# A change to a kernel

A Trainium2 kernel in raw Bass. Each change is traced through the code before it is run; then its result is given, and at the end why.

## The inputs

From the reference program:

~~~python
kernel_name = 'mk_vit_tower_d1_tok_img1024_r4_0273de'
~~~

The reference program's inputs, by name, type and shape:

~~~text
x: float32 [8, 256, 256, 1]
L0_tok_Wa: float32 [1024, 1]
L0_tok_ba: float32 [1]
L0_tok_Wd1: float32 [3072, 3]
L0_tok_bd1: float32 [3]
L0_tok_Wd2: float32 [12288, 3]
L0_tok_bd2: float32 [3]
L0_tok_Wd3: float32 [49152, 3]
L0_tok_bd3: float32 [3]
L0_attn_W_in: float32 [1024, 256]
L0_attn_conv_w: float32 [512, 1, 4]
L0_attn_conv_b: float32 [512]
L0_attn_W_x: float32 [544, 512]
L0_attn_W_dt: float32 [512, 512]
L0_attn_b_dt: float32 [512]
L0_attn_A_log: float32 [512, 16]
L0_attn_D: float32 [512]
L0_attn_W_out: float32 [256, 512]
L0_ffn_w1: float32 [1024, 256]
L0_ffn_b1: float32 [1024]
L0_ffn_w2: float32 [256, 1024]
L0_ffn_b2: float32 [256]
~~~

## The kernel

This version passes the check below. Parts that the changes do not touch are left out, as marked.

~~~python
from contextlib import ExitStack
import numpy as np
import concourse.bass as bass
from concourse import mybir
P = 128
SETS = 2
IMG = 4
SIDE = 256
ROWS = 8
RB = SIDE // ROWS
TOK = IMG * SIDE
NTOK = SETS * TOK
INNER = 512
MT = INNER // P
KT = SIDE // P
STATE = 16
GRP = 2 * SIDE
GROUPS = NTOK // GRP
GPS = TOK // GRP
HID = 1024
HT = HID // P
BANK = 512
EPS = 1e-5
MAGIC = 12582912.0
HALF = ROWS // 2
PAIR = 2 * GRP
CAP = 20.0
NLOG = 12
QCHUNK = 256
QCHUNKS = NTOK // QCHUNK
P_CONVW, P_CONVB, P_BDT, P_D, P_B1, P_GATE = 0, 16, 20, 24, 28, 36
P_COLS = P_GATE + NLOG
def build(nc, x, wa, wd3, wd2, wd1, w_in_t, w_x, w_dt_t, w_out_t, w1_t, w2_t, params, b2_rep, out):
# ... lines 34 to 37 left out
    AX = mybir.AxisListType
    ADD, SUB, MUL, MAX, MIN = ALU.add, ALU.subtract, ALU.mult, ALU.max, ALU.min
    ctx = ExitStack()
    with ctx:
        def sb(name, cols, dt=fp32):
            return ctx.enter_context(nc.sbuf_tensor(name, [P, cols], dt))
        def sem(name):
            return ctx.enter_context(nc.semaphore(name))
# ... lines 46 to 52 stand in the diff
        fold = sb("fold", MT * INNER)
        gw = sb("gw", MT * 64)
        woutT = sb("woutT", MT * SIDE)
        w1q = sb("w1q", KT * HID, bf16)
# ... lines 57 to 64 stand in the diff
        ones_blk = sb("ones_blk", P)
        one_row = sb("one_row", P)
        small = sb("small", 480)
        ps = ctx.enter_context(nc.psum_tensor("ps", [P, 8 * BANK], fp32))
        def bank(n):
            return ps[:, n * BANK:(n + 1) * BANK]
        X0, DZ, GB, OB = 0, (4, 5, 2, 3), 6, 7
        LAST = (0, 1, GB, OB) + DZ
        cursor = [0]
        def cut(n):
# ... lines 75 to 81 stand in the diff
        ex9 = cut(NLOG)
        sm3 = cut(4)
        k3 = cut(4)
        gain = cut(NLOG)
        ngain = cut(NLOG)
# ... lines 87 to 98 left out
        s_w = cut(2)
        inv_w = cut(2)
# ... lines 101 to 106 left out
        s_2 = cut(1)
        magic = cut(1)
        cap = cut(1)
        def tile(n, cols=2048):
# ... lines 111 to 113 left out
        silz = tile(3)
        dtb = [tile(4), tile(5)]
        rec = [tile(6), tile(7)]
        wx_raw = tile(8)
        wdt_raw = tile(9)
        w1_raw = tile(10)
# ... lines 120 to 138 stand in the diff
        b2_loaded = sem("b2_loaded")
        out_stored = sem("out_stored")
# ... lines 141 to 143 left out
        dve_step = sem("dve_step")
        fold_summed = sem("fold_summed")
        fold_ready = sem("fold_ready")
        dots_done = sem("dots_done")
        logits_summed = sem("logits_summed")
        logits_centred = sem("logits_centred")
        gate_exp_done = sem("gate_exp_done")
# ... lines 151 to 156 left out
        xn_turned = sem("xn_turned")
# ... lines 158 to 163 left out
        silz_ready = sem("silz_ready")
# ... lines 165 to 174 left out
        y_ready = sem("y_ready")
        mixed = sem("mixed")
# ... lines 177 to 180 left out
        amax_spread = sem("amax_spread")
        scale_read = sem("scale_read")
# ... lines 183 to 189 stand in the diff
        up_ready = sem("up_ready")
        gelu_done = sem("gelu_done")
        h_shifted = sem("h_shifted")
# ... lines 193 to 203 stand in the diff
                  .then_inc(wa_loaded, 16)
            for l, src in ((2, wd1), (1, wd2), (0, wd3)):
                dst = WD[l][0]
                v = src.rearrange("(k g n) o -> g k (n o)", k=3, g=RB)
                for b in range(IMG):
                    sp.dma_start(dst[b * RB:(b + 1) * RB, :].rearrange("p (k n) -> p k n", k=3), v)\
                      .then_inc(wd_loaded[l], 16)
            sp.dma_start(wx_raw.rearrange("p (m n) -> p m n", m=MT),
# ... lines 212 to 223 stand in the diff
                         w2_t.rearrange("(k p) n -> p k n", p=P)).then_inc(wffn_loaded, 16)
# ... lines 225 to 236 stand in the diff
            pool.wait_ge(pool_step, 1)
            pool.affine_select(out=ident[:, :], in_=ident[:, :], compare_op=ALU.not_equal, fill=1.0,
                               base=0, pattern=[[-1, P]], channel_multiplier=1).then_inc(ident_ready, 1)
            steps = [1]
            def link(ins):
# ... lines 242 to 247 stand in the diff
                    hs = slice(h * HALF, (h + 1) * HALF)
                    pool.tensor_tensor(out=rstd[:, hs], in0=ve[:, hs], in1=mhalf[:, hs], op=ALU.pow)\
                        .then_inc(rstd_ready, 1)
                    pool.wait_ge(rstd_ready, 2 * n + h + 1)
# ... lines 252 to 267 left out
            def gate_outputs(g):
                for m in range(MT):
                    pool.wait_ge(state_out, MT * g + m + 1)
                    if m % 2 == 0:
                        pool.wait_ge(silz_ready, 2 * g + m // 2 + 1)
                    if m == 0 and g == GPS:
                        pool.wait_ge(mixed, ROWS)
                    cm = slice(m * GRP, (m + 1) * GRP)
                    yo = y[:, m * TOK:(m + 1) * TOK].rearrange("p (r b g) -> p b g r", r=ROWS, b=IMG)
                    yo = yo[:, 2 * (g % GPS):2 * (g % GPS) + 2]
                    pool.tensor_tensor(out=yo, in0=rec[g % 2][:, cm].rearrange("p (b g r) -> p b g r", b=2, r=ROWS),
# ... lines 279 to 285 stand in the diff
            deviations(1)
            spread_gate(1, 0)
# ... lines 288 to 296 left out
            spread_gate(3, 0)
            spread_gate(3, 1)
# ... lines 299 to 315 stand in the diff
                                                lhsT=wbc[:, c * INNER + it * P:c * INNER + (it + 1) * P],
# ... lines 317 to 325 stand in the diff
                if j % 2:
                    pe.wait_ge(xn_tail, j // 2 + 1)
                for k in range(KT):
                    for r in range(HALF):
                        at = ((j % 2) * HALF + r) * SIDE + k * P
                        last = nc.tensor.transpose(bank(banks[k])[:, r * P:(r + 1) * P],
                                                   xn[:, at:at + P], ident[:, :])
                last.then_inc(xn_turned, 1)
            def project(part, g, m):
                n = MT * g + m
                if part == 0 and n >= 2:
                    pe.wait_ge(conv_done, n - 1)
                if part == 1 and (g >= 1 or m >= 2):
                    pe.wait_ge(dt_done, n + 1)
                for k in range(KT):
                    c = k * 2 * INNER + part * INNER + m * P
                    last = nc.tensor.matmul(bank(X0 + m % 2 if part == 0 else DZ[m]), lhsT=winT[:, c:c + P],
                                            rhs=xnT[:, k * NTOK + g * GRP:k * NTOK + (g + 1) * GRP],
                                            start=k == 0, stop=k == KT - 1)
                last.then_inc((xp_ready, z_ready)[part], 1)
            def gate_rows(g):
# ... lines 347 to 353 left out
                last.then_inc(gate_summed, 1)
            def time_step(g, m):
                if m % 2 == 0 and (g or m == 0):
                    pe.wait_ge(silz_ready, 2 * (g if g else 1) - 1 + m // 2)
                for k in range(MT):
                    last = nc.tensor.matmul(bank(DZ[m]), lhsT=fold[:, k * INNER + m * P:k * INNER + (m + 1) * P],
                                            rhs=xcv[g % 2][:, k * GRP:(k + 1) * GRP],
                                            start=k == 0, stop=k == MT - 1)
                last.then_inc(u_ready, 1)
            def mix_tile(n, m, b):
                at = m * TOK + (n % ROWS) * P
                return nc.tensor.matmul(bank(b)[:, 0:SIDE], lhsT=y[:, at:at + P],
                                        rhs=woutT[:, m * SIDE:(m + 1) * SIDE],
                                        start=m == 0, stop=m == MT - 1)
            def group(g):
                nxt = g + 1 < GROUPS
                same_set = nxt and g % GPS == 0
                if nxt and g != GPS - 1:
# ... lines 372 to 379 stand in the diff
                time_step(g, 1)
                if same_set:
# ... lines 382 to 385 left out
                if g % GPS == GPS - 1:
                    pe.wait_ge(gate_ready, g + 1)
# ... lines 388 to 395 stand in the diff
                    project(1, g, 0)
                    pe.wait_ge(xnT_ready, 8)
# ... lines 398 to 407 left out
            def turn_maxima(n, cols, b):
                pe.wait_ge(amax_ready, n + 1)
                for c in range(cols):
                    last = nc.tensor.transpose(bank(b)[0:1, c * P:(c + 1) * P], amax[:, c:c + 1], ident[:, :])
                last.then_inc(amax_turned, 1)
            def spread_maximum(n, cols, b):
                pe.wait_ge(row_ready, n + 1)
                nc.tensor.matmul(bank(b)[:, 256:256 + cols], lhsT=one_row[0:1, :], rhs=row[0:1, 0:cols],
# ... lines 416 to 438 stand in the diff
            pe.wait_ge(conv_done, MT * GROUPS)
            for r in range(ROWS):
                if r >= 3:
                    pe.wait_ge(h2_done, r - 2)
                for m in range(MT):
# ... lines 444 to 459 stand in the diff
            turn(7, (4, 5))
            turn_maxima(1, 1, X0)
# ... lines 462 to 464 left out
            for c in range(NTOK // TOK):
                for m in range(HT):
# ... lines 467 to 471 left out
                    for half in range(2):
                        if m == 0:
                            pe.wait_ge(xq_ready, 2 * c + half + 1)
                        at = c * TOK + half * BANK
                        for k in range(KT):
                            last = nc.tensor.matmul(bank(2 * (n % 4) + half),
                                                    lhsT=w1q[:, k * HID + m * P:k * HID + (m + 1) * P],
                                                    rhs=xq[:, k * NTOK + at:k * NTOK + at + BANK],
                                                    start=k == 0, stop=k == KT - 1)
                    last.then_inc(up_ready, 1)
# ... lines 482 to 499 stand in the diff
            A = nc.scalar.activation
            steps = [0]
            def link(ins):
# ... lines 503 to 511 stand in the diff
                    act.wait_ge(xn_turned, 2 * n)
                s = n % SETS
                for r in range(HALF, HALF + 2):
                    at = s * 2048 + r * SIDE
                    last = A(xn[:, r * SIDE:(r + 1) * SIDE], img[:, at:at + SIDE], ACT.Identity,
                             scale=rstd[:, r:r + 1], bias=nmr[:, r:r + 1])
                last.then_inc(xn_back, 1)
            def take_turned(j, banks, quantise=False):
                act.wait_ge(xn_turned, j + 1)
                for k in range(KT):
                    src = bank(banks[k]).rearrange("p (r n) -> p r n", r=HALF)
                    if j < 2 * SETS:
                        s, r0 = j // 2, (j % 2) * HALF
                        at = k * NTOK + s * TOK
                        dst = xnT[:, at:at + TOK].rearrange("p (n r) -> p r n", r=ROWS)[:, r0:r0 + HALF]
                    else:
                        at = k * NTOK + (j - 2 * SETS) * HALF * P
                        dst = xnT[:, at:at + BANK].rearrange("p (r n) -> p r n", r=HALF)
                    if quantise:
                        last = A(dst, src, ACT.Identity, scale=inv_x, bias=magic)
                    else:
                        A(dst, src, ACT.Copy).then_inc(xnT_ready, 1)
                if quantise:
                    last.then_inc(x_shifted, 1)
            def last_tap(g, m):
                act.wait_ge(xp_ready, MT * g + m + 1)
                if g >= 1 and m == 0:
                    act.wait_ge(xcv_ready, 2 * g)
                A(conv[:, m * GRP:(m + 1) * GRP], bank(X0 + m % 2), ACT.Identity,
                  scale=par[:, P_CONVW + 4 * m + 3:P_CONVW + 4 * m + 4],
                  bias=par[:, P_CONVB + m:P_CONVB + m + 1]).then_inc(tap_ready, 1)
# ... lines 543 to 555 left out
            def silu_z(g, p):
                act.wait_ge(z_ready, MT * g + 2 * p + 2)
                if g >= 1 and p == 0:
                    act.wait_ge(y_ready, MT * g)
                b = DZ[2 * p]
                A(silz[:, p * PAIR:(p + 1) * PAIR], ps[:, b * BANK:(b + 2) * BANK], ACT.Silu)\
                    .then_inc(silz_ready, 1)
            def gate_sigmoid(g):
# ... lines 564 to 569 left out
                A(v, v, ACT.Exp, scale=-1.0).then_inc(gate_ready, 1)
            def decay(g, m, n):
# ... lines 572 to 575 left out
                A(t, t, ACT.Exp, scale=-1.0).then_inc(alpha_ready, n)
            def group(g):
                nxt = g + 1 < GROUPS
                same_set = nxt and g % GPS == 0
                crossing = g % GPS == GPS - 1
                if nxt and not crossing:
                    last_tap(g + 1, 0)
                    last_tap(g + 1, 1)
                gate_sigmoid(g)
# ... lines 585 to 592 stand in the diff
                if crossing:
                    take_turned(g + 1, (X0, X0 + 1))
# ... lines 595 to 597 left out
                soft_plus(g, 2)
                if crossing:
# ... lines 600 to 605 stand in the diff
                    last_tap(g + 1, 1)
                if nxt:
# ... lines 608 to 610 left out
                if crossing and nxt:
                    last_tap(g + 1, 2)
                    last_tap(g + 1, 3)
# ... lines 614 to 637 stand in the diff
            nc.scalar.preload_act_table_set("natural_log_exp_and_others")
            group(0)
            group(1)
            group(2)
            act.wait_ge(w_scale_ready, 1)
            for i, raw in enumerate((w1_raw, w2_raw)):
                A(raw, raw, ACT.Identity, scale=inv_w[:, i:i + 1], bias=magic).then_inc(w_shifted, 1)
            group(3)
            norm_back(3)
            act.wait_ge(scale_ready, 1)
# ... lines 648 to 655 left out
            act.wait_ge(scale_ready, 2)
            act.wait_ge(gelu_done, 2 * HT)
            hv = hid.rearrange("p (k n) -> p k n", k=HT)
            for c in range(1, QCHUNKS):
                t = hv[:, :, c * QCHUNK:(c + 1) * QCHUNK]
                A(t, t, ACT.Identity, scale=inv_h, bias=magic).then_inc(h_shifted, 1)
        @block.vector
        def _(dve):
            V = nc.vector
            steps = [0]
            def step(ins):
                ins.then_inc(dve_step, 1)
                steps[0] += 1
                return steps[0]
            def link(ins):
                dve.wait_ge(dve_step, step(ins))
            def constants():
                link(V.memset(gates[0:STATE, 0:128], 0.0))
                link(V.memset(ones_blk[:, :], 0.0))
                for b in range(IMG):
                    step(V.memset(ones_blk[b * RB:(b + 1) * RB, b * RB:(b + 1) * RB], 1.0))
# ... lines 677 to 753 stand in the diff
                    hi = lh[:, 2 * n:4 * n].rearrange("p (r two w) -> p two r w", two=2, w=cols)
                    vs = step(V.tensor_scalar(v, v, gain[:, g + 1:g + 2], None, MUL))
                    step(V.scalar_tensor_tensor(lo[:, 0], h, gain[:, g:g + 1], a, MUL, ADD))
                    step(V.scalar_tensor_tensor(lo[:, 1], h, ngain[:, g:g + 1], a, MUL, ADD))
# ... lines 758 to 764 stand in the diff
            def slot_stats(s, r):
                at = s * 2048 + r * SIDE
                return step(V.bn_stats(stats[:, 6 * r:6 * r + 6], img[:, at:at + SIDE]))
            def variances(n, h, last):
                dve.wait_ge(dve_step, last)
                for r in range(h * HALF, (h + 1) * HALF):
                    last = step(V.bn_aggr(mv[:, 2 * r:2 * r + 2], stats[:, 6 * r:6 * r + 6]))
                dve.wait_ge(dve_step, last)
                V.tensor_scalar(ve[:, h * HALF:(h + 1) * HALF],
                                mv.rearrange("p (r c) -> p c r", c=2)[:, 1, h * HALF:(h + 1) * HALF],
                                EPS, None, ADD).then_inc(var_ready, 1)
            def norm(n):
                s = n % SETS
                def slots(a, b, done):
                    for r in range(a, b):
                        at = s * 2048 + r * SIDE
                        ins = V.tensor_scalar(xn[:, r * SIDE:(r + 1) * SIDE], img[:, at:at + SIDE],
                                              mv[:, 2 * r:2 * r + 1], rstd[:, r:r + 1], SUB, MUL)
                    ins.then_inc(done, 1)
                if n >= 1:
                    dve.wait_ge(xn_turned, 2 * n)
                    dve.wait_ge(xn_back, n)
                dve.wait_ge(rstd_ready, 2 * n + 1)
                slots(0, HALF, xn_front)
                dve.wait_ge(rstd_ready, 2 * n + 2)
                V.scalar_tensor_tensor(nmr[:, HALF:], mv.rearrange("p (r c) -> p c r", c=2)[:, 0, HALF:], -1.0,
                                       rstd[:, HALF:], MUL, MUL).then_inc(norm_ready, 1)
                slots(HALF + 2, ROWS, xn_tail)
# ... lines 793 to 828 left out
            def add_mixed(n, banks):
                s = n % SETS
                for r in range(ROWS):
# ... lines 832 to 834 left out
                    V.tensor_tensor(t, t, bank(banks[r])[:, 0:SIDE], SUB).then_inc(h2_done, 1)
# ... lines 836 to 842 left out
            def row_maximum(n, cols, b):
                dve.wait_ge(amax_turned, n + 1)
                V.tensor_reduce(row[0:1, 0:cols], bank(b)[0:1, 0:cols * P].rearrange("p (c n) -> p c n", c=cols),
                                AX.X, MAX).then_inc(row_ready, 1)
            def scales(n, cols, b, scale, inv):
                dve.wait_ge(amax_spread, n + 1)
                V.tensor_scalar(scale, bank(b)[:, 256:256 + cols], 1e-6, 1.0 / 127.0, MAX, MUL)\
                    .then_inc(scale_read, 1)
                dve.wait_ge(scale_read, n + 1)
                return V.reciprocal(inv, scale)
            def statistics(s):
                for h in range(2):
                    for r in range(h * HALF, (h + 1) * HALF):
                        last = slot_stats(s, r)
# ... lines 857 to 893 stand in the diff
            time_step(1, 1)
            time_step(1, 2)
# ... lines 896 to 909 left out
            convolve(3, 3)
# ... lines 911 to 918 stand in the diff
            for i, (raw, q) in enumerate(((w1_raw, w1q), (w2_raw, w2q))):
                dve.wait_ge(w_shifted, i + 1)
                V.tensor_scalar(q[:, :], raw, MAGIC, None, SUB).then_inc(wq_ready, 1)
# ... lines 922 to 929 left out
            recur(3, 3, 1)
# ... lines 931 to 950 stand in the diff
            step(V.tensor_reduce(amax_x[:, 2:3], xn[:, 0:HALF * SIDE], AX.X, MAX, apply_absolute_value=True))
# ... lines 952 to 954 left out
            V.tensor_reduce(amax[:, 0:1], amax_x, AX.X, MAX).then_inc(amax_ready, 1)
# ... lines 956 to 958 left out
            V.tensor_scalar(b1s, par[:, P_B1:P_B1 + HT], s_1, None, MUL).then_inc(scale_ready, 1)
            dve.wait_ge(xnT_ready, 12)
            for c in range(4):
                if c < 2:
# ... lines 963 to 965 left out
                    dve.wait_ge(dve_step, st)
# ... lines 967 to 971 left out
                ins.then_inc(xq_ready, 1)
# ... lines 973 to 977 left out
            dve.wait_ge(dve_step, st)
            V.tensor_reduce(amax[:, 0:1], amax_h, AX.X, MAX).then_inc(amax_ready, 1)
            row_maximum(2, 1, 0)
            link(scales(2, 1, 0, s_h, inv_h))
            V.tensor_tensor(s_2, s_h, s_w[:, 1:2], MUL).then_inc(scale_ready, 1)
            dve.wait_ge(scale_ready, 2)
            hv = hid.rearrange("p (k n) -> p k n", k=HT)
# ... lines 985 to 990 stand in the diff
                c0 = slice(t * P, (t + 1) * P)
                link(V.tensor_scalar(hv[:, :, c0], hv[:, :, c0], inv_h, MAGIC, MUL, ADD))
                V.tensor_scalar(qv[:, :, c0], hv[:, :, c0], MAGIC, None, SUB).then_inc(hq_ready, 1)
            for c in range(1, QCHUNKS):
                dve.wait_ge(h_shifted, c)
                c0 = slice(c * QCHUNK, (c + 1) * QCHUNK)
                V.tensor_scalar(qv[:, :, c0], hv[:, :, c0], MAGIC, None, SUB).then_inc(hq_ready, 1)
# ... lines 998 to 1030 left out
~~~

## The check

Each version is built for the chip and then run in the instruction-level simulator with its race detector on. The run must end, and the outputs must be finite and agree with the reference within bounds. A version can fail by a data race, a semaphore race, a deadlock, NaN or inf, wrong values, a read of memory that it has not written, or a refusal by the build. The simulator fills memory that was never written with NaN and refuses most reads of bytes that still belong to an earlier tile.

## Change 1, to the kernel above

~~~diff
--- before.py
+++ after.py
@@ -46,7 +46,7 @@
         img = sb("img", SETS * ROWS * SIDE)
         arena = sb("arena", 24576)
         wd_buf = sb("wd_buf", 6144)
-        coef = sb("coef", 2688)
+        coefs = [sb(f"coef{i}", 2688) for i in range(SETS)]
         lh = sb("lh", 2048)
         xnT = sb("xnT", KT * NTOK)
         winT = sb("winT", KT * 2 * INNER)
@@ -57,8 +57,6 @@
         w2q = sb("w2q", HT * SIDE, bf16)
         gates = sb("gates", 2 * GRP)
         gate_row = sb("gate_row", GRP)
-        b2_parts = sb("b2_parts", SIDE, bf16)
-        ones_bf = sb("ones_bf", P, bf16)
         par = sb("par", P_COLS)
         b2s = sb("b2s", SIDE)
         ident = sb("ident", P)
@@ -75,7 +73,6 @@
             cursor[0] += n
             return small[:, cursor[0] - n:cursor[0]]
         acc10 = cut(NLOG)
-        lsc = cut(NLOG)
         lg = cut(NLOG)
         lgm = cut(NLOG)
         mx3 = cut(4)
@@ -120,19 +117,21 @@
         w2_raw = tile(11)
         hid = arena[:, 0:HT * NTOK]
         hidq = arena[:, HT * NTOK:HT * NTOK * 3 // 2].bitcast(bf16)
-        wbc = xnT[0:STATE, 0:2 * INNER]
+        wbc = silz[0:STATE, 0:2 * INNER]
         y = wd_buf[:, 0:MT * TOK]
         xq = wd_buf[:, MT * TOK:].bitcast(bf16)
         xn = lh
         WD = [(wd_buf[:, 0:4608], 4, 128), (wd_buf[:, 4608:5760], 2, 64), (wd_buf[:, 5760:6048], 1, 32)]
         wa_sb = wd_buf[:, 6048:6080]
-        C = [coef[:, 0:2048], coef[:, 2048:2560], coef[:, 2560:2688]]
+        C = [(c[:, 0:2048], c[:, 2048:2560], c[:, 2560:2688]) for c in coefs]
         x_loaded0 = sem("x_loaded0")
+        x_loaded0b = sem("x_loaded0b")
         x_loaded1 = sem("x_loaded1")
         wa_loaded = sem("wa_loaded")
         wd_loaded = [sem(f"wd_loaded{l}") for l in range(3)]
         par_loaded = sem("par_loaded")
         wx_loaded = sem("wx_loaded")
+        wbc_loaded = sem("wbc_loaded")
         win_loaded = sem("win_loaded")
         wout_loaded = sem("wout_loaded")
         wffn_loaded = sem("wffn_loaded")
@@ -183,7 +182,8 @@
         w_scale_ready = sem("w_scale_ready")
         w_shifted = sem("w_shifted")
         wq_ready = sem("wq_ready")
-        b2_ready = sem("b2_ready")
+        b2_added = sem("b2_added")
+        analysed = sem("analysed")
         scale_ready = sem("scale_ready")
         x_shifted = sem("x_shifted")
         xq_ready = sem("xq_ready")
@@ -193,11 +193,11 @@
         hq_ready = sem("hq_ready")
         down_ready = sem("down_ready")
         out_ready = sem("out_ready")
-        x_loaded = (x_loaded0, x_loaded1)
         block = ctx.enter_context(nc.Block())
         @block.sync
         def _(sp):
-            sp.dma_start(img[:, 0:2048], x[0, :, :]).then_inc(x_loaded0, 16)
+            sp.dma_start(img[:, 0:1024], x[0, :, 0:1024]).then_inc(x_loaded0, 16)
+            sp.dma_start(img[:, 1024:2048], x[0, :, 1024:2048]).then_inc(x_loaded0b, 16)
             sp.dma_start(par[:, :], params[:, :]).then_inc(par_loaded, 16)
             for b in range(IMG):
                 sp.dma_start(wa_sb[b * RB:(b + 1) * RB, :], wa.rearrange("(g n) o -> g (n o)", g=RB))\
@@ -212,12 +212,12 @@
                          w_x[2 * STATE:, :].rearrange("(m p) n -> p m n", p=P)).then_inc(wx_loaded, 16)
             sp.dma_start(wdt_raw.rearrange("p (m n) -> p m n", m=MT),
                          w_dt_t.rearrange("(m p) n -> p m n", p=P)).then_inc(wx_loaded, 16)
+            sp.dma_start(img[:, 2048:4096], x[1, :, :]).then_inc(x_loaded1, 16)
             for c in range(2):
                 sp.dma_start(wbc[:, c * INNER:(c + 1) * INNER],
-                             w_x[c * STATE:(c + 1) * STATE, :]).then_inc(wx_loaded, 16)
+                             w_x[c * STATE:(c + 1) * STATE, :]).then_inc(wbc_loaded, 16)
             sp.dma_start(winT[:, :].rearrange("p (k n) -> p k n", k=KT),
                          w_in_t.rearrange("(k p) n -> p k n", p=P)).then_inc(win_loaded, 16)
-            sp.dma_start(img[:, 2048:4096], x[1, :, :]).then_inc(x_loaded1, 16)
             sp.dma_start(w1_raw.rearrange("p (k n) -> p k n", k=KT),
                          w1_t.rearrange("(k p) n -> p k n", p=P)).then_inc(wffn_loaded, 16)
             sp.dma_start(w2_raw.rearrange("p (k n) -> p k n", k=HT),
@@ -225,12 +225,13 @@
             sp.dma_start(woutT[:, :].rearrange("p (m n) -> p m n", m=MT),
                          w_out_t.rearrange("(m p) n -> p m n", p=P)).then_inc(wout_loaded, 16)
             sp.dma_start(b2s[:, :], b2_rep[:, :]).then_inc(b2_loaded, 16)
-            for c in range(QCHUNKS):
-                sp.wait_ge(out_ready, 2 * (c + 1))
-                s, r = divmod(2 * c, ROWS)
-                sp.dma_start(out[s, :, r * SIDE:(r + 2) * SIDE],
-                             img[:, s * 2048 + r * SIDE:s * 2048 + (r + 2) * SIDE]).then_inc(out_stored, 16)
-            sp.wait_ge(out_stored, 16 * QCHUNKS)
+            tiles = [(2 * c, 2) for c in range(QCHUNKS - 1)] + [(2 * QCHUNKS - 2, 1), (2 * QCHUNKS - 1, 1)]
+            for t, n in tiles:
+                sp.wait_ge(out_ready, t + n)
+                s, r = divmod(t, ROWS)
+                sp.dma_start(out[s, :, r * SIDE:(r + n) * SIDE],
+                             img[:, t * SIDE:(t + n) * SIDE]).then_inc(out_stored, 16)
+            sp.wait_ge(out_stored, 16 * len(tiles))
         @block.gpsimd
         def _(pool):
             pool.memset(ident[:, :], 0.0).then_inc(pool_step, 1)
@@ -242,6 +243,30 @@
                 ins.then_inc(pool_step, 1)
                 steps[0] += 1
                 pool.wait_ge(pool_step, steps[0])
+            def analyse():
+                tmp = rec[0]
+                pool.wait_ge(x_loaded1, 16)
+                for l in range(3):
+                    rows, cols = WD[l][1], WD[l][2]
+                    n = 2 * rows * cols
+                    src = C[1][l - 1][:, 0:4 * rows * cols] if l else img[:, 2048:4096]
+                    v = src.rearrange("p (n two) -> p two n", two=2)
+                    link(pool.tensor_tensor(out=tmp[:, 0:n], in0=v[:, 0], in1=v[:, 1], op=ADD))
+                    link(pool.tensor_tensor(out=tmp[:, n:2 * n], in0=v[:, 0], in1=v[:, 1], op=SUB))
+                    v = tmp[:, 0:2 * n].rearrange("p (q r two w) -> p two q r w", q=2, two=2, w=cols)
+                    c = C[1][l].rearrange("p (q t r w) -> p t q r w", q=2, t=2, w=cols)
+                    link(pool.tensor_tensor(out=c[:, 0], in0=v[:, 0], in1=v[:, 1], op=ADD))
+                    pool.tensor_tensor(out=c[:, 1], in0=v[:, 0], in1=v[:, 1], op=SUB).then_inc(analysed, 1)
+                    pool.wait_ge(analysed, l + 1)
+                    if l == 0:
+                        deviations(0)
+            def add_bias():
+                pool.wait_ge(b2_loaded, 16)
+                pool.wait_ge(scale_ready, 2)
+                link(pool.tensor_tensor(out=b2s[:, :], in0=b2s[:, :], in1=s_2.broadcast_to([P, SIDE]), op=MUL))
+                for t in range(SETS * ROWS):
+                    h = img[:, t * SIDE:(t + 1) * SIDE]
+                    pool.tensor_tensor(out=h, in0=h, in1=b2s[:, :], op=ADD).then_inc(b2_added, 1)
             def deviations(n):
                 for h in range(2):
                     pool.wait_ge(var_ready, 2 * n + h + 1)
@@ -279,7 +304,7 @@
                                        in1=silz[:, cm].rearrange("p (b g r) -> p b g r", b=2, r=ROWS),
                                        op=MUL).then_inc(y_ready, 1)
                     pool.wait_ge(y_ready, MT * g + m + 1)
-            deviations(0)
+            analyse()
             spread_gate(0, 0)
             spread_gate(0, 1)
             gate_inputs(0)
@@ -299,17 +324,19 @@
             gate_inputs(3)
             gate_outputs(3)
             deviations(3)
+            add_bias()
         @block.tensor
         def _(pe):
-            def fold_weights():
-                pe.wait_ge(wx_loaded, 4 * 16)
-                for it in range(MT):
-                    for ot in range(MT):
-                        last = nc.tensor.matmul(bank(it),
-                                                lhsT=wx_raw[:, ot * INNER + it * P:ot * INNER + (it + 1) * P],
-                                                rhs=wdt_raw[:, ot * INNER:(ot + 1) * INNER],
-                                                start=ot == 0, stop=ot == MT - 1)
-                    last.then_inc(fold_summed, 1)
+            def fold_weights(it):
+                pe.wait_ge(wx_loaded, 2 * 16)
+                for ot in range(MT):
+                    last = nc.tensor.matmul(bank(it),
+                                            lhsT=wx_raw[:, ot * INNER + it * P:ot * INNER + (it + 1) * P],
+                                            rhs=wdt_raw[:, ot * INNER:(ot + 1) * INNER],
+                                            start=ot == 0, stop=ot == MT - 1)
+                last.then_inc(fold_summed, 1)
+            def fold_means():
+                pe.wait_ge(wbc_loaded, 2 * 16)
                 for it in range(MT):
                     for c in range(2):
                         last = nc.tensor.matmul(bank(DZ[0])[:, it * 64:(it + 1) * 64],
@@ -317,9 +344,9 @@
                                                 rhs=gates[0:STATE, c * 64:(c + 1) * 64],
                                                 start=c == 0, stop=c == 1)
                 last.then_inc(fold_summed, 1)
-            def gate_logits(s):
-                pe.wait_ge(dots_done, s + 1)
-                nc.tensor.matmul(bank(OB)[:, 0:NLOG], lhsT=ones_blk[:, :], rhs=acc10,
+            def gate_logits(n, a, b):
+                pe.wait_ge(dots_done, n + 1)
+                nc.tensor.matmul(bank(OB)[:, 3 * a:3 * b], lhsT=ones_blk[:, :], rhs=acc10[:, 3 * a:3 * b],
                                  start=True, stop=True).then_inc(logits_summed, 1)
             def turn(j, banks):
                 pe.wait_ge((xn_front, xn_back)[j % 2], j // 2 + 1)
@@ -372,8 +399,6 @@
                     project(0, g + 1, 0)
                     project(0, g + 1, 1)
                 gate_rows(g)
-                if g == 0:
-                    gate_logits(1)
                 time_step(g, 0)
                 if same_set:
                     project(0, g + 1, 2)
@@ -388,8 +413,13 @@
                     turn(g + 2, (OB, GB))
                 if g == GPS:
                     turn_maxima(0, 2, OB)
+                if not nxt:
+                    project(1, g, 0)
+                    project(1, g, 1)
                 time_step(g, 3)
-                if g == 0:
+                if g == GPS:
+                    spread_maximum(0, 2, OB)
+                if g == 0 or not nxt:
                     project(1, g, 2)
                     project(1, g, 3)
                 elif g == GPS - 1:
@@ -416,23 +446,30 @@
                                  start=True, stop=True).then_inc(amax_spread, 1)
             pe.wait_ge(consts_ready, 1)
             pe.wait_ge(ident_ready, 1)
-            gate_logits(0)
-            fold_weights()
+            gate_logits(0, 0, 3)
+            fold_weights(0)
+            gate_logits(1, 3, 4)
+            fold_weights(1)
+            fold_weights(2)
             pe.wait_ge(fold_ready, 2)
             turn(0, (0, 1))
-            pe.wait_ge(fold_ready, MT)
-            turn(1, (2, 3))
+            fold_weights(3)
+            pe.wait_ge(fold_ready, 3)
+            turn(1, (2, 5))
+            fold_means()
             pe.wait_ge(win_loaded, 16)
             pe.wait_ge(xnT_ready, 4)
-            for m in range(MT):
-                project(0, 0, m)
+            project(0, 0, 0)
+            project(0, 0, 1)
+            gate_logits(2, 0, 4)
+            project(0, 0, 2)
+            project(0, 0, 3)
             pe.wait_ge(fold_ready, MT + 1)
             project(1, 0, 0)
             project(1, 0, 1)
             group(0)
             group(1)
             group(2)
-            spread_maximum(0, 2, OB)
             pe.wait_ge(wout_loaded, 16)
             pe.wait_ge(y_ready, MT * GPS)
             pe.wait_ge(scale_read, 1)
@@ -444,16 +481,18 @@
                     last = mix_tile(r, m, (OB, X0, X0 + 1)[r % 3])
                 last.then_inc(mixed, 1)
             group(3)
-            for m in range(MT):
+            for m in range(2):
                 pe.wait_ge(y_ready, MT * (GROUPS - 1) + m + 1)
                 if m == 0:
                     pe.wait_ge(xnT_ready, 12)
                 for r in range(ROWS):
-                    if m == 0 and r in (4, 6):
-                        pe.wait_ge(silz_ready, 2 * GROUPS - 3 + r // 2)
-                    last = mix_tile(ROWS + r, m, LAST[r])
-                    if m == MT - 1:
-                        last.then_inc(mixed, 1)
+                    if m == 0 and r == 4:
+                        pe.wait_ge(silz_ready, 2 * GROUPS)
+                    mix_tile(ROWS + r, m, LAST[r])
+            pe.wait_ge(y_ready, MT * GROUPS)
+            for r in range(ROWS):
+                mix_tile(ROWS + r, 2, LAST[r])
+                mix_tile(ROWS + r, 3, LAST[r]).then_inc(mixed, 1)
             pe.wait_ge(h2_done, ROWS + 4)
             turn(6, (GB, OB))
             pe.wait_ge(h2_done, 2 * ROWS)
@@ -482,18 +521,15 @@
             turn_maxima(2, 1, 0)
             spread_maximum(2, 1, 0)
             pe.wait_ge(gelu_done, 2 * HT)
-            pe.wait_ge(b2_ready, 1)
             for t in range(SETS * ROWS):
                 if t >= 6:
                     pe.wait_ge(out_ready, t - 5)
-                nc.tensor.matmul(bank(2 + t % 6)[:, 0:SIDE], lhsT=ones_bf[:, :], rhs=b2_parts[:, :],
-                                 start=True, stop=False)
                 pe.wait_ge(hq_ready, t + 1 if t < 2 else t // 2 + 2)
                 for k in range(HT):
                     last = nc.tensor.matmul(bank(2 + t % 6)[:, 0:SIDE],
                                             lhsT=hidq[:, k * NTOK + t * P:k * NTOK + (t + 1) * P],
                                             rhs=w2q[:, k * SIDE:(k + 1) * SIDE],
-                                            start=False, stop=k == HT - 1)
+                                            start=k == 0, stop=k == HT - 1)
                 last.then_inc(down_ready, 1)
         @block.scalar
         def _(act):
@@ -503,9 +539,9 @@
                 ins.then_inc(act_step, 1)
                 steps[0] += 1
                 act.wait_ge(act_step, steps[0])
-            def gate_functions(s):
-                act.wait_ge(logits_centred, s + 1)
-                A(ex9, lgm, ACT.Exp).then_inc(gate_exp_done, 1)
+            def gate_functions(n, a, b):
+                act.wait_ge(logits_centred, n + 1)
+                A(ex9[:, 3 * a:3 * b], lgm[:, 3 * a:3 * b], ACT.Exp).then_inc(gate_exp_done, 1)
             def norm_back(n):
                 act.wait_ge(norm_ready, n + 1)
                 if n >= 1:
@@ -585,8 +621,6 @@
                 soft_plus(g, 0)
                 if same_set:
                     last_tap(g + 1, 2)
-                if g == 0:
-                    gate_functions(1)
                 if crossing:
                     norm_back(g // GPS + 1)
                 soft_plus(g, 1)
@@ -600,6 +634,9 @@
                     take_turned(g + 2, (OB, GB))
                 if not nxt:
                     decay(g, 2, 1)
+                    nc.scalar.preload_act_table_set("silu_and_others")
+                    silu_z(g, 0)
+                    nc.scalar.preload_act_table_set("natural_log_exp_and_others")
                 soft_plus(g, 3)
                 if crossing and nxt:
                     last_tap(g + 1, 0)
@@ -614,24 +651,32 @@
                 nc.scalar.preload_act_table_set("silu_and_others")
                 if nxt:
                     silu_x(g + 1)
-                if g:
+                if g and nxt:
                     silu_z(g, 0)
                 silu_z(g, 1)
                 nc.scalar.preload_act_table_set("natural_log_exp_and_others" if nxt else "gelu_and_others")
             nc.scalar.preload_act_table_set("natural_log_exp_and_others")
             act.wait_ge(par_loaded, 16)
             act.wait_ge(consts_ready, 1)
-            gate_functions(0)
-            for it in range(MT):
+            gate_functions(0, 0, 3)
+            gate_functions(1, 3, 4)
+            def take_fold(it):
                 act.wait_ge(fold_summed, it + 1)
                 A(fold[:, it * INNER:(it + 1) * INNER], bank(it), ACT.Copy).then_inc(fold_ready, 1)
+            take_fold(0)
+            take_fold(1)
+            take_fold(2)
+            norm_back(0)
+            take_turned(0, (0, 1))
+            take_fold(3)
+            take_turned(1, (2, 5))
             act.wait_ge(fold_summed, MT + 1)
             A(gw[:, :], bank(DZ[0])[:, 0:64 * MT], ACT.Copy).then_inc(fold_ready, 1)
-            norm_back(0)
-            take_turned(0, (0, 1))
-            take_turned(1, (2, 3))
-            for m in range(MT):
-                last_tap(0, m)
+            last_tap(0, 0)
+            last_tap(0, 1)
+            gate_functions(2, 0, 4)
+            last_tap(0, 2)
+            last_tap(0, 3)
             nc.scalar.preload_act_table_set("silu_and_others")
             silu_x(0)
             silu_z(0, 0)
@@ -677,77 +722,79 @@
                 step(V.memset(gates[0:STATE, 0:1], 1.0 / STATE))
                 step(V.memset(gates[0:STATE, 96:97], 1.0 / STATE))
                 step(V.memset(acc10, 0.0))
-                for a, b, v in ((0, 6, 0.125), (6, 9, 0.25), (9, 12, 0.5)):
-                    step(V.memset(lsc[:, a:b], v))
                 for l, v in enumerate((1 / 64, 1 / 64, 1 / 16, 1 / 4)):
                     step(V.memset(k3[:, l:l + 1], v))
                 step(V.memset(mhalf, -0.5))
                 step(V.memset(cap, CAP))
                 step(V.memset(magic, MAGIC))
-                step(V.memset(ones_bf[:, :], 1.0))
                 link(V.memset(one_row[:, :], 1.0))
-            def analyse(s, levels):
-                if 0 in levels:
-                    dve.wait_ge(x_loaded[s], 16)
-                    if s:
-                        dve.wait_ge(xn_turned, 2)
-                for l in levels:
-                    src = C[l - 1][:, 0:4 * WD[l][1] * WD[l][2]] if l else img[:, s * 2048:(s + 1) * 2048]
+            def analyse():
+                for l in range(3):
                     rows, cols = WD[l][1], WD[l][2]
                     n = 2 * rows * cols
+                    src = C[0][l - 1][:, 0:4 * rows * cols] if l else img[:, 0:2048]
                     v = src.rearrange("p (n two) -> p two n", two=2)
-                    step(V.tensor_tensor(lh[:, 0:n], v[:, 0], v[:, 1], ADD))
-                    link(V.tensor_tensor(lh[:, n:2 * n], v[:, 0], v[:, 1], SUB))
+                    for h in range(1 if l else 2):
+                        if l == 0:
+                            dve.wait_ge((x_loaded0, x_loaded0b)[h], 16)
+                        a, b = (0, n) if l else (h * n // 2, (h + 1) * n // 2)
+                        step(V.tensor_tensor(lh[:, a:b], v[:, 0, a:b], v[:, 1, a:b], ADD))
+                        last = step(V.tensor_tensor(lh[:, n + a:n + b], v[:, 0, a:b], v[:, 1, a:b], SUB))
+                    dve.wait_ge(dve_step, last)
                     v = lh[:, 0:2 * n].rearrange("p (q r two w) -> p two q r w", q=2, two=2, w=cols)
-                    c = C[l].rearrange("p (q t r w) -> p t q r w", q=2, t=2, w=cols)
+                    c = C[0][l].rearrange("p (q t r w) -> p t q r w", q=2, t=2, w=cols)
                     step(V.tensor_tensor(c[:, 0], v[:, 0], v[:, 1], ADD))
                     link(V.tensor_tensor(c[:, 1], v[:, 0], v[:, 1], SUB))
-            def dots(s):
-                if s == 0:
-                    dve.wait_ge(wa_loaded, IMG * 16)
-                waste = lh[:, :].bitcast(bf16)
-                done = [step(V.scalar_tensor_tensor(waste[:, 2048:2080], C[2][:, 0:32], 1.0, wa_sb, MUL, MUL,
-                                                    accum_out=acc10[:, 0:1]))] * 2
-                for l in (2, 1, 0):
-                    if s == 0:
-                        dve.wait_ge(wd_loaded[l], IMG * 16)
-                    w, rows, cols = WD[l]
-                    n = rows * cols
-                    wv = w.rearrange("p (n o) -> p o n", o=3)
-                    for o in range(3):
-                        at = 3 + 3 * (2 - l) + o
-                        h = 2048 * (at % 2)
-                        dve.wait_ge(dve_step, done.pop(0))
-                        ins = V.scalar_tensor_tensor(waste[:, h:h + 3 * n], C[l][:, n:4 * n], 1.0, wv[:, o],
-                                                     MUL, MUL, accum_out=acc10[:, at:at + 1])
-                        if l == 0 and o == 2:
-                            ins.then_inc(dots_done, 1)
-                        else:
-                            done.append(step(ins))
-            def centre_logits(s):
-                dve.wait_ge(logits_summed, s + 1)
-                link(V.tensor_tensor(lg, bank(OB)[:, 0:NLOG], lsc, MUL))
-                link(V.tensor_tensor(lg, lg, par[:, P_GATE:P_GATE + NLOG], ADD))
-                l9 = lg.rearrange("p (l o) -> p l o", o=3)
-                link(V.tensor_reduce(mx3, l9, AX.X, MAX))
-                V.tensor_tensor(lgm.rearrange("p (l o) -> p l o", o=3), l9,
-                                mx3.unsqueeze(2).broadcast_to([P, 4, 3]), SUB).then_inc(logits_centred, 1)
-            def gains(s):
-                dve.wait_ge(gate_exp_done, s + 1)
-                e9 = ex9.rearrange("p (l o) -> p l o", o=3)
-                link(V.tensor_reduce(sm3, e9, AX.X, ADD))
-                link(V.reciprocal(sm3, sm3))
-                link(V.tensor_tensor(sm3, sm3, k3, MUL))
-                link(V.tensor_tensor(gain.rearrange("p (l o) -> p l o", o=3), e9,
-                                     sm3.unsqueeze(2).broadcast_to([P, 4, 3]), MUL))
-                link(V.tensor_scalar(ngain, gain, -1.0, None, MUL))
+            wasted = [[], []]
+            def dot(s, l, o, final=0):
+                w, rows, cols = WD[min(l, 2)]
+                n = rows * cols
+                if s == 0 and o == 0:
+                    dve.wait_ge(wd_loaded[l] if l < 3 else wa_loaded, IMG * 16)
+                if s == 1 and o == 0:
+                    dve.wait_ge(analysed, min(l, 2) + 1)
+                at = 3 + 3 * (2 - l) + o if l < 3 else 0
+                if len(wasted[s]) > 1:
+                    dve.wait_ge(*wasted[s][-2])
+                waste = (lh[:, :], rec[1])[s].bitcast(bf16)[:, 2048 * (len(wasted[s]) % 2):]
+                if l < 3:
+                    c, wo, m = C[s][l][:, n:4 * n], w.rearrange("p (n o) -> p o n", o=3)[:, o], 3 * n
+                else:
+                    c, wo, m = C[s][2][:, 0:n], wa_sb, n
+                ins = V.scalar_tensor_tensor(waste[:, 0:m], c, 0.5 ** (min(l, 2) + 1), wo, MUL, MUL,
+                                             accum_out=acc10[:, at:at + 1])
+                if final:
+                    ins.then_inc(dots_done, 1)
+                    wasted[s].append((dots_done, final))
+                else:
+                    wasted[s].append((dve_step, step(ins)))
+            def centre_logits(k, a, b):
+                dve.wait_ge(logits_summed, k + 1)
+                c = slice(3 * a, 3 * b)
+                link(V.tensor_tensor(lg[:, c], bank(OB)[:, c], par[:, P_GATE + 3 * a:P_GATE + 3 * b], ADD))
+                l9 = lg[:, c].rearrange("p (l o) -> p l o", o=3)
+                link(V.tensor_reduce(mx3[:, a:b], l9, AX.X, MAX))
+                V.tensor_tensor(lgm[:, c].rearrange("p (l o) -> p l o", o=3), l9,
+                                mx3[:, a:b].unsqueeze(2).broadcast_to([P, b - a, 3]), SUB)\
+                    .then_inc(logits_centred, 1)
+            def gains(k, a, b):
+                dve.wait_ge(gate_exp_done, k + 1)
+                c = slice(3 * a, 3 * b)
+                e9 = ex9[:, c].rearrange("p (l o) -> p l o", o=3)
+                sm = sm3[:, a:b]
+                link(V.tensor_reduce(sm, e9, AX.X, ADD))
+                link(V.reciprocal(sm, sm))
+                link(V.tensor_tensor(sm, sm, k3[:, a:b], MUL))
+                link(V.tensor_tensor(gain[:, c].rearrange("p (l o) -> p l o", o=3), e9,
+                                     sm.unsqueeze(2).broadcast_to([P, b - a, 3]), MUL))
+                link(V.tensor_scalar(ngain[:, c], gain[:, c], -1.0, None, MUL))
             def synthesise(s, levels):
                 if 2 in levels:
-                    link(V.tensor_scalar(C[2][:, 0:32], C[2][:, 0:32], gain[:, 0:1], None, MUL))
+                    link(V.tensor_scalar(C[s][2][:, 0:32], C[s][2][:, 0:32], gain[:, 0:1], None, MUL))
                 for l in levels:
                     rows, cols = WD[l][1], WD[l][2]
                     n = rows * cols
-                    a, h, v, d = (C[l][:, i * n:(i + 1) * n].rearrange("p (r w) -> p r w", w=cols)
+                    a, h, v, d = (C[s][l][:, i * n:(i + 1) * n].rearrange("p (r w) -> p r w", w=cols)
                                   for i in range(4))
                     g = 3 + 3 * (2 - l)
                     lo = lh[:, 0:2 * n].rearrange("p (r two w) -> p two r w", two=2, w=cols)
@@ -758,7 +805,7 @@
                     dve.wait_ge(dve_step, vs)
                     step(V.scalar_tensor_tensor(hi[:, 0], d, gain[:, g + 2:g + 3], v, MUL, ADD))
                     link(V.scalar_tensor_tensor(hi[:, 1], d, ngain[:, g + 2:g + 3], v, MUL, ADD))
-                    dst = img[:, s * 2048:(s + 1) * 2048] if l == 0 else C[l - 1][:, 0:4 * n]
+                    dst = img[:, s * 2048:(s + 1) * 2048] if l == 0 else C[s][l - 1][:, 0:4 * n]
                     o = dst.rearrange("p (n two) -> p two n", two=2)
                     step(V.tensor_tensor(o[:, 0], lh[:, 0:2 * n], lh[:, 2 * n:4 * n], ADD))
                     link(V.tensor_tensor(o[:, 1], lh[:, 0:2 * n], lh[:, 2 * n:4 * n], SUB))
@@ -857,37 +904,50 @@
                     variances(s, h, last)
             constants()
             V.memset(acc10[:, 0:1], 0.0).then_inc(consts_ready, 1)
-            analyse(0, (0, 1, 2))
+            analyse()
+            dot(0, 3, 0)
+            for l in (2, 1):
+                for o in range(3):
+                    dot(0, l, o, final=int((l, o) == (1, 2)))
             dve.wait_ge(par_loaded, 16)
+            dot(0, 0, 0)
+            centre_logits(0, 0, 3)
             step(V.tensor_scalar(capb, par[:, P_BDT:P_BDT + MT], -1.0, CAP, MUL, ADD))
             step(V.tensor_scalar(dneg, par[:, P_D:P_D + MT], -1.0, None, MUL))
-            dots(0)
-            centre_logits(0)
-            gains(0)
-            synthesise(0, (2, 1, 0))
+            dot(0, 0, 1)
+            gains(0, 0, 3)
+            dot(0, 0, 2, final=2)
+            dve.wait_ge(dots_done, 2)
+            synthesise(0, (2,))
+            centre_logits(1, 3, 4)
+            synthesise(0, (1,))
+            gains(1, 3, 4)
+            synthesise(0, (0,))
             statistics(0)
             norm(0)
-            analyse(1, (0,))
+            for l in (0, 1, 2):
+                for o in range(3):
+                    dot(1, l, o)
+            dot(1, 3, 0, final=3)
             convolve(0, 0)
             convolve(0, 1)
-            analyse(1, (1, 2))
+            centre_logits(2, 0, 4)
             convolve(0, 2)
+            gains(2, 0, 4)
             convolve(0, 3)
-            dots(1)
+            dve.wait_ge(xn_turned, 2)
+            synthesise(1, (2, 1))
             convolve(1, 0)
             convolve(1, 1)
-            centre_logits(1)
+            synthesise(1, (0,))
             time_step(0, 0)
             convolve(1, 2)
-            gains(1)
-            synthesise(1, (2, 1))
             time_step(0, 1)
             convolve(1, 3)
+            statistics(1)
             time_step(0, 2)
-            synthesise(1, (0,))
+            norm(1)
             time_step(0, 3)
-            statistics(1)
-            norm(1)
             recur(0, 0, 2)
             recur(0, 2, 2)
             time_step(1, 0)
@@ -911,8 +971,8 @@
             time_step(2, 2)
             row_maximum(0, 2, OB)
             time_step(2, 3)
+            scales(0, 2, OB, s_w, inv_w).then_inc(w_scale_ready, 1)
             recur(2, 0, 2)
-            scales(0, 2, OB, s_w, inv_w).then_inc(w_scale_ready, 1)
             recur(2, 2, 2)
             add_mixed(2, (OB, X0, X0 + 1) * 3)
             norm(2)
@@ -931,20 +991,6 @@
             dve.wait_ge(xn_tail, 3)
             dve.wait_ge(xn_back, 3)
             step(V.tensor_reduce(amax_x[:, 1:2], xn[:, HALF * SIDE:], AX.X, MAX, apply_absolute_value=True))
-            dve.wait_ge(b2_loaded, 16)
-            rest = b2s[:, :]
-            rows3 = []
-            for i in range(3):
-                whole = coef[:, (2 * i) * SIDE:(2 * i + 1) * SIDE].bitcast(bf16)[:, 0:SIDE]
-                mine = coef[:, (2 * i) * SIDE:(2 * i + 1) * SIDE].bitcast(bf16)[:, SIDE:]
-                left = coef[:, (2 * i + 1) * SIDE:(2 * i + 2) * SIDE]
-                link(V.tensor_copy(whole, rest))
-                step(V.tensor_scalar(mine, whole, ident[:, i:i + 1], None, MUL))
-                link(V.tensor_tensor(left, rest, whole, SUB))
-                rest = left
-                rows3.append(mine)
-            link(V.tensor_tensor(rows3[0], rows3[0], rows3[1], ADD))
-            V.tensor_tensor(b2_parts[:, :], rows3[0], rows3[2], ADD).then_inc(b2_ready, 1)
             add_mixed(3, LAST)
             norm(3)
             dve.wait_ge(xn_front, 4)
@@ -985,6 +1031,7 @@
             qv = hidq.rearrange("p (k n) -> p k n", k=HT)
             def emit(t):
                 dve.wait_ge(down_ready, t + 1)
+                dve.wait_ge(b2_added, t + 1)
                 h = img[:, t * SIDE:(t + 1) * SIDE]
                 V.scalar_tensor_tensor(h, bank(2 + t % 6)[:, 0:SIDE], s_2, h, MUL, ADD).then_inc(out_ready, 1)
             for t in range(2):
~~~

### Trace

1. The diff, hunk by hunk.
 - `coef` becomes two `coefs`. `b2_parts`, `ones_bf` and `lsc` go.
 - `wbc` moves from `xnT` to `silz`. `C` gains a set index.
 - New semaphores: `x_loaded0b`, `wbc_loaded`, `b2_added`, `analysed`.
 - SP: image 0 loads in halves, image 1 earlier, and the last output pair is split.
 - Pool: `analyse` for set 1 (scratch `rec[0]`) and `add_bias`.
 - PE: the fold is split per bank, logits come in three calls on bank 7, `turn(1)` uses banks 2 and 5, `spread_maximum(0)` and the z projections of group 3 move earlier, the last mix is reordered, and the bias matmul goes.
 - ACT: matching `gate_functions` and `take_fold`; `silu_z(3,0)` moves earlier.
 - DVE: per-tap `dot`, logits in pieces, `statistics(1)` and `norm(1)` before `time_step(0, 3)`, `scales(0)` earlier, the b2 splitting gone, and `emit` waits for `b2_added`.

2. Space, bytes per partition: img 16384, arena 98304, wd_buf 24576, coefs 21504, lh 8192, xnT 16384, winT 8192, fold 8192, gw 1024, woutT 4096, w1q 4096, w2q 4096, gates 4096, gate_row 2048, par 192, b2s 1024, three 512s, small 1920. The sum is 225856, and 224 KiB is 229376, so 3520 remain. The Trainium skill (SBUF page) speaks of about 208 KiB, 212992 bytes, after descriptor scratch. The old total was 215872 and built, so that carve-out is not the limit in force here. It fits the physical size.

3. `wbc` in `silz`. The DMA writes it, and `fold_means` waits `wbc_loaded` 32 and reads it. The first other writer is `silu_z(0,0)`, which waits `z_ready` 2 from `project(1,0,1)`, later on PE. The Trainium skill's TensorE page says matmuls complete in program order. Closed. `wx_loaded` now counts two DMAs, and 32 is the full count.

4. Pool `analyse`. Level 0: n = 2·4·128 = 1024, so `tmp` uses 2048 columns of `rec[0]`. Level 1: n = 256, source 512 columns of `C[1][0]`. Level 2 reads 128 columns of `C[1][1]`. Every instruction is followed by a wait through `link` or `analysed`, which the GPSIMD rule on consecutive instructions asks for where partitions cross. Operands are SBUF only. `deviations(0)` sits after level 0 and needs `var_ready` from DVE `statistics(0)`, which needs nothing from `analysed`. No cycle.

5. DVE `analyse` half h=0 touches pairs 0..511, image columns 0..1023, covered by `x_loaded0`; h=1 waits for `x_loaded0b`. The scale `0.5 ** (min(l, 2) + 1)` gives 1/8, 1/8, 1/4, 1/2 for l = 3, 2, 1, 0, equal to the removed `lsc`. Columns: l=2 gives 3..5, l=1 gives 6..8, l=0 gives 9..11.

6. Logits. `dots_done` 1 follows tap (1,2), 2 follows (0,2), 3 follows set 1. Could `gate_logits(1, 3, 4)` write bank 7 while DVE reads it? DVE's read in `centre_logits(0, 0, 3)` is linked before `dot(0, 0, 2, final=2)`. Closed. Could set 1's dots overwrite `acc10` under a matmul? They follow `centre_logits(1, 3, 4)`, which waited `logits_summed` 2. Closed. `ex9` is rewritten at `logits_centred` 3, after `gains(1, 3, 4)` linked its reads.

7. `waste`. Set 0 uses `lh` halves of 2048 bf16, and at most 1536 are written. `dve.wait_ge(dots_done, 2)` guards `synthesise(0, (2,))`. Set 1 uses `rec[1]`, leaving `xn` (= `lh`) to the transposes; `dve.wait_ge(xn_turned, 2)` stands before `synthesise(1, (2, 1))`. Closed.

8. PE start-up. `turn(0,(0,1))` needs `fold_ready` 2 (banks 0, 1 copied). `turn(1,(2,5))` needs 3 (bank 2 copied). ACT runs `take_fold` 0, 1, 2, then `norm_back(0)`, `take_turned(0)`, `take_fold(3)`, `take_turned(1)`; PE issues their producers in the same order. `gate_logits(1)` waits on DVE, which waits on ACT's first Exp, which precedes the folds. `gate_functions(2)` sits after `last_tap(0, 1)`; DVE's `centre_logits(2)` needs only taps 0 and 1, and PE's `gate_logits(2)` precedes `project(0, 0, 2)`. No cycle. `project(1,0,1)` on bank 5 follows `xnT_ready` 4.

9. `norm(1)` now precedes `time_step(0, 3)`. It waits `rstd_ready` 3, from Pool's `deviations(1)`, which stands after `gate_inputs(0)`. Does `gate_inputs(0)` wait for DVE's `time_step(0, 3)`? If so, DVE and Pool wait on each other. Its body is left out. The visible order has ACT's `gate_sigmoid(g)` ahead of every `soft_plus`, which would let Pool gate the inputs before the time steps; that does not settle it. This stays open as a deadlock risk. The buffers are safe: `xn_turned` 2 follows `norm_back(0)`'s reads of `rstd` and `nmr`.

10. `spread_maximum(0)` in group 2 waits `row_ready` 1; DVE's `row_maximum` follows `time_step(2, 2)`, whose PE part is not after the spread. `scales(0)` then runs before `recur(2, 0, 2)`. The later mix on bank 7 waits `scale_read` 1. Closed.

11. Group 3. `project(1, 3, 0)` and `(1, 3, 1)` wait `dt_done` 13 and 14 and write banks 4, 5 before `time_step(3, 3)` writes bank 3. `silu_z(3, 0)` waits `z_ready` 14 and `y_ready` 12, so group 2's `silz` is read first. It needs nothing of `soft_plus(3, 3)`. The mix at r = 4 waits `silz_ready` 8, covering banks 4, 5, 2, 3. Each r has its own bank, so the open accumulations do not share zero regions.

12. Bias. Before, PSUM held b2 plus the sum, scaled by `s_2`; now `b2s * s_2` is added to img and the sum is scaled alone: the same value. `add_bias` waits `scale_ready` 2, after `norm(3)` and the transposes that follow `norm_back(3)`. `emit(t)` waits `b2_added` t+1. The down matmul now starts at k == 0. The removed `b2_ready` has no remaining waiter.

13. Output tiles: (0,2)…(12,2), (14,1), (15,1), nine DMAs; the final wait is 144. Slices end at column 4096. Closed.

14. Weighing: no race, bad operand or value error follows from the printed lines. The riskiest access is `norm(1)`'s new place against `gate_inputs(0)`, whose deciding lines are left out; a deadlock there is possible but not shown. For memory, the riskiest is Pool's write of img in `add_bias`, closed by `dve.wait_ge(b2_added, t + 1)`. The forecast is a pass, with deadlock as the main alternative.

Verdict before the run: it passes the check (chance of passing: 66 in 100).

### Result

The version passed the check.

## Why change 1 passed

A near version failed with a data race:

~~~text
RaceCondition: Single-core race (core 0)
WRITE(lh) without proper synchronization with prior op WRITE(lh) which is DVE instruction #39, but this WRITE is only synchronized with DVE instructions through #37.
[cut]
~~~

From that version to this one:

~~~diff
--- before.py
+++ after.py
@@ -747,5 +747,5 @@
                     link(V.tensor_tensor(c[:, 1], v[:, 0], v[:, 1], SUB))
             wasted = [[], []]
-            def dot(s, l, o, final=False):
+            def dot(s, l, o, final=0):
                 w, rows, cols = WD[min(l, 2)]
                 n = rows * cols
@@ -756,5 +756,5 @@
                 at = 3 + 3 * (2 - l) + o if l < 3 else 0
                 if len(wasted[s]) > 1:
-                    dve.wait_ge(dve_step, wasted[s][-2])
+                    dve.wait_ge(*wasted[s][-2])
                 waste = (lh[:, :], rec[1])[s].bitcast(bf16)[:, 2048 * (len(wasted[s]) % 2):]
                 if l < 3:
@@ -766,6 +766,7 @@
                 if final:
                     ins.then_inc(dots_done, 1)
+                    wasted[s].append((dots_done, final))
                 else:
-                    wasted[s].append(step(ins))
+                    wasted[s].append((dve_step, step(ins)))
             def centre_logits(k, a, b):
                 dve.wait_ge(logits_summed, k + 1)
@@ -908,5 +909,5 @@
             for l in (2, 1):
                 for o in range(3):
-                    dot(0, l, o, final=(l, o) == (1, 2))
+                    dot(0, l, o, final=int((l, o) == (1, 2)))
             dve.wait_ge(par_loaded, 16)
             dot(0, 0, 0)
@@ -916,5 +917,6 @@
             dot(0, 0, 1)
             gains(0, 0, 3)
-            dot(0, 0, 2, final=True)
+            dot(0, 0, 2, final=2)
+            dve.wait_ge(dots_done, 2)
             synthesise(0, (2,))
             centre_logits(1, 3, 4)
@@ -927,5 +929,5 @@
                 for o in range(3):
                     dot(1, l, o)
-            dot(1, 3, 0, final=True)
+            dot(1, 3, 0, final=3)
             convolve(0, 0)
             convolve(0, 1)
~~~

The easiest place to break is the scratch `waste`, written by every `dot` in one of two halves, of `lh` for set 0 and of `rec[1]` for set 1. It holds because each dot, the final ones included, records its own semaphore in `wasted`, and `dve.wait_ge(*wasted[s][-2])` waits for the dot that last used the same half.

Set 0, this version: dots number 0 to 9. `dot(0, 1, 2)` is number 6, half 0, recorded as `(dots_done, 1)`. `dot(0, 0, 0)` takes half 1 and waits for number 5; `dot(0, 0, 1)` takes half 0 and waits `dots_done` 1. `dve.wait_ge(dots_done, 2)` then covers the last dot before `synthesise` rewrites `lh`.

In the near version the final dot appended nothing. The list still held six entries, so `dot(0, 0, 0)` reused half 0 and waited only for entry 4, `dot(0, 1, 0)`. The message's "only synchronized with DVE instructions through #37" likely means that dot, and #39 likely `dot(0, 1, 2)`, two later. The near version also lacked the `dots_done` 2 wait before `synthesise`; its message does not name that place.

The deciding rule comes from the message: two DVE writes of the same bytes need a wait, queue order notwithstanding. The Trainium skill warns of same-engine read-after-write.

On a chip. No chip run of this version is shown, and a pass in the simulator leaves that open.

The trace in hindsight. The forecast was right. Step 7 holds the deciding place, but only in part: it sized the halves (1536 of 2048) and quoted the waits `dots_done` 2 and `xn_turned` 2, yet closed without running the `wasted[s][-2]` list past a final dot, where the near version raced.



Step 9 rested on the left-out body of `gate_inputs`; the pass settles that deadlock doubt for the simulator. Step 2's space total, 225856 of 229376 bytes, recounts, and the build accepted it. Steps 6, 8 and 11 recount against the printed waits.

To carry over. When a change rotates scratch halves by the length of a list of completions, run the list by hand past every instruction that signals a different semaphore: it must be recorded too, or both the half and the wait go wrong for the next writer.
